# A change to a kernel

A Trainium2 kernel in raw Bass. Each change is traced through the code before it is run; then its result is given, and at the end why.

## The inputs

The reference program's inputs, by name, type and shape:

~~~text
x: float32 [16, 64, 512]
ctx_4096: float32 [16, 64, 512]
pos_BxS2: int32 [16, 64]
mask_BxSxS2_ik0: int32 [16, 64, 64]
mask_1x1xSxS2_ff0: float32 [1, 1, 64, 64]
g_xattn: float32 [2]
g_ffn: float32 [2]
L0_xattn_Wq: float32 [512, 4096]
L0_xattn_Wk: float32 [512, 1024]
L0_xattn_Wv: float32 [512, 1024]
L0_xattn_Wo: float32 [4096, 512]
L0_ffn_gate_w: float32 [16, 512]
L0_ffn_u: float32 [896, 512]
L0_ffn_g: float32 [896, 512]
L0_ffn_d: float32 [512, 896]
L1_xattn_Wq: float32 [4096, 512]
L1_xattn_Wk: float32 [1024, 512]
L1_xattn_Wv: float32 [1024, 512]
L1_xattn_Wo: float32 [512, 4096]
L1_xattn_q_norm_w: float32 [128]
L1_xattn_k_norm_w: float32 [128]
L1_ffn_A: float32 [4, 16, 512]
L1_ffn_B: float32 [4, 512, 16]
L1_ffn_Wr: float32 [4, 512]
~~~

## The kernel

This version passes the check below. Parts that the changes do not touch are left out, as marked.

~~~python
from contextlib import ExitStack
import concourse.bass as bass
import numpy as np
from concourse import mybir
P = 128
B, S, E = 16, 64, 512
T = B * S
NT = T // P
KC = E // P
H, G, D = 32, 8, 128
J = H // G
GB = 4
NB = G // GB
BW = GB * D
HALF = T // 2
PAIRS = NT // 2
JS = J * S
QT = HALF // 2
WD = 2 * D
W0 = 3
SC = PAIRS * JS
QB = 32
NQ = SC // QB
# ... lines 24 to 29 left out
RG = NX + FI
LX, LR, LO = 4, 16, 512
LM = LX * LR
LN = LM + LX
# ... lines 34 to 40 left out
FR = mybir.dt.float32r
# ... lines 42 to 50 left out
def build(nc, x, ctx_t, pos, mask0, mask1, gate_in, wq0, wq1, wk0, wk1, wv0, wv1, wo0, wo1, up_t, rglu_t, down_t,
# ... lines 52 to 54 left out
    class Stage:
        def __init__(self, name, again=None, earlier=None):
            self.name, self.made, self.earlier = name, again.made if again else {}, earlier or {}
        def __getitem__(self, what):
            if what not in self.made:
                self.made[what] = stack.enter_context(nc.semaphore(f"{self.name}_{what}"))
# ... lines 61 to 63 left out
    def alloc(where, *buffers):
        return [where.enter_context(nc.sbuf_tensor(n, shape, dt)) for n, shape, dt in buffers]
    with stack:
# ... lines 67 to 73 left out
        hT_hi, hT_lo = alloc(stack, ("hT_hi", [P, KC, T], FR), ("hT_lo", [P, KC, T], FR))
        with ExitStack() as a:
            wo_last_b1, = alloc(a, ("wo_last_b1", [P, 2, E], FR))
# ... lines 77 to 83 stand in the diff
            ("zero_b", [P, 1], F32))
        with ExitStack() as a:
# ... lines 86 to 91 left out
        mask_i, = alloc(stack, ("mask_i", [P, 2, PAIRS, 2, QB], I32))
        mask1_sb, qk_in, qk_w, _ = alloc(stack, ("mask1_sb", [P, 2, QB], F32), ("qk_in", [P, 2], F32), ("qk_w", [P, 1], F32),
# ... lines 94 to 106 left out
        with ExitStack() as a:
            _, l_lg, l_top, l_rep, l_ex, l_sum, l_rec, l_m, mT = alloc(
# ... lines 109 to 129 left out
        with ExitStack() as a:
            _, wo_last_a = alloc(a, ("pad_glu", [P, KC, RG], F32), ("wo_last_a", [P, 2, E], FR))
        with ExitStack() as a:
            _, sg, gu, hid = alloc(
                a, ("pad_gated", [P, 4, KC, P], F32), ("sg", [P, 2, FH], F32), ("gu", [P, 2, FH], F32),
                ("hid", [P, FI], F32))
        with ExitStack() as a:
            a_raw, b_raw, a_mean, gate_l = alloc(
                a, ("a_raw", [P, KC, LN], F32), ("b_raw", [P, LO], F32), ("a_mean", [P, LN], F32), ("gate_l", [P, 1], F32))
        with ExitStack() as a:
            _, t2_lo, t3_hi, t3_lo, s2_lo = alloc(
# ... lines 141 to 148 stand in the diff
            u_raw, = alloc(a, ("u_raw", [P, KC, FI], F32))
        with ExitStack() as here:
# ... lines 151 to 159 left out
            r_t, r_s, r_q = alloc(here, ("r_t", [P, SC // 2], F32), ("r_s", [P, NQ], F32), ("r_q", [P, NQ], F32))
# ... lines 161 to 163 left out
            kT, qT = alloc(here, ("kT", [P, 2, HALF], F32), ("qT", [P, 2, J, HALF], F32))
            with ExitStack() as a:
                q_t1, q_t2 = alloc(a, ("q_t1", [P, 2, HALF], F32), ("q_t2", [P, 2, HALF], F32))
            q_sq, _ = alloc(here, ("q_sq", [P, J, HALF], F32), ("pad_router", [P, 64], F32))
            mx_a, mx_c, sm_a, sm_c, p_rec = alloc(
# ... lines 169 to 175 stand in the diff
            dT_hi, dT_lo, _, uT_hi, uT_lo, hdT_hi, hdT_lo = alloc(
                here, ("dT_hi", [P, FT, E], FR), ("dT_lo", [P, FT, E], FR), ("pad_up", [P, T], F32), ("uT_hi", [P, KC, FI], FR),
# ... lines 178 to 194 left out
        ln_signals = {"sd": 2, "rs": 2} | dict.fromkeys(("stats", "moments", "normed", "transposed", "hi", "lo"), NT)
        att = [Stage("att")]
        att.append(Stage("att", att[0], att_signals))
        lns = [Stage("ln")]
# ... lines 199 to 220 left out
        def ln_sd(act, c, h, parts=HALVES):
            act.wait_ge(*c("moments", parts[h][1]))
            own = slice(*parts[h])
            nc.scalar.activation(ln_sd_sb[:, own], ln_mv[:, own, 1], ACT.Sqrt, bias=eps_ln[:, 0:1]).then_inc(c["sd"], 1)
        def ln_rs(dve, c, h, parts=HALVES):
            dve.wait_ge(*c("sd", h + 1))
            own = slice(*parts[h])
            nc.vector.reciprocal(ln_rs_sb[:, own], ln_sd_sb[:, own]).then_inc(c["rs"], 1)
        def ln_rs_act(act, c, h, parts=HALVES):
            act.wait_ge(*c("moments", parts[h][1]))
            own = slice(*parts[h])
            nc.scalar.activation(ln_sd_sb[:, own], ln_mv[:, own, 1], ACT.Ln, bias=eps_ln[:, 0:1]).then_inc(c["sd"], 1)
            act.wait_ge(*c("sd", h + 1))
            nc.scalar.activation(ln_rs_sb[:, own], ln_sd_sb[:, own], ACT.Exp, bias=zero_b[:, 0:1], scale=-0.5).then_inc(c["rs"], 1)
        def ln_norm(dve, c, i):
# ... lines 236 to 238 left out
                dve.wait_ge(*c("transposed", i - 1))
            nc.vector.tensor_scalar(ln_buf[:, i % 2, :], x_sb[:, i, :], ln_mv[:, i, 0:1], ln_rs_sb[:, i:i + 1],
# ... lines 241 to 250 stand in the diff
        def ln_high(act, c, i):
# ... lines 252 to 261 stand in the diff
            for i in range(PAIRS, NT):
                ln_low(dve, c, i)
# ... lines 264 to 270 left out
        def prep_sync(sp):
            c = prep
            for k in range(KC):
                sp.dma_start(kw_raw[0][:, k, :], wv0[0, :, k, :]).then_inc(kv[f"first{k}"], 16)
                sp.dma_start(c_raw[:, k, 0:HALF], ctx_t[0, k]).then_inc(c[f"ctx{k}"], 16)
            for k in range(KC):
                sp.dma_start(c_raw[:, k, HALF:T], ctx_t[1, k]).then_inc(c[f"ctx{KC + k}"], 16)
# ... lines 278 to 283 left out
        def prep_pool(pool):
# ... lines 285 to 289 left out
            nc.gpsimd.memset(eps_rms[:, :], D * EPS).then_inc(c["consts"], 1)
# ... lines 291 to 299 left out
        def prep_dve(dve):
# ... lines 301 to 306 left out
            nc.vector.tensor_tensor(pos_f[:, :], pos_f[:, :], pos_t[:, :], ALU.add).then_inc(c["pos_ok"], 1)
# ... lines 308 to 311 left out
            for m in range(2 * KC):
                k, half = m % KC, m // KC
                if half == 0:
                    dve.wait_ge(kv["w_hi"], k + 1)
                    nc.vector.tensor_tensor(kw_lo[0][:, k, :], kw_raw[0][:, k, :], kw_hi[0][:, k, :].bitcast(F32),
                                            ALU.subtract).then_inc(kv["w0_lo"], 1)
# ... lines 318 to 321 left out
                nc.vector.tensor_tensor(cT_lo[:, k, own], c_raw[:, k, own], cT_hi[:, k, own].bitcast(F32), ALU.subtract).then_inc(c["ctx_lo"], 1)
        def prep_act(act):
# ... lines 324 to 327 left out
            for m in range(2 * KC):
                k, half = m % KC, m // KC
                if half == 0:
                    act.wait_ge(kv[f"first{k}"], 16)
                    nc.scalar.activation(kw_hi[0][:, k, :], kw_raw[0][:, k, :], ACT.Copy).then_inc(kv["w_hi"], 1)
# ... lines 333 to 336 left out
                nc.scalar.activation(cT_hi[:, k, own], c_raw[:, k, own], ACT.Copy).then_inc(c["ctx_hi"], 1)
# ... lines 338 to 347 left out
        def tables_act(act, h):
            for kind in range(2):
                act.wait_ge(prep["tables_t"], 2 * h + kind + 1)
                nc.scalar.activation((cos_q, sin_q)[kind][:, h * HALF:(h + 1) * HALF], ps_b[2 + kind][:, :], ACT.Copy).then_inc(prep["tables"], 1)
# ... lines 352 to 440 left out
        def kv_pe(pe):
# ... lines 442 to 464 left out
            for n in range(LATE):
# ... lines 466 to 468 left out
                for i in range(NT) if n else range(4, NT):
# ... lines 470 to 478 left out
                    bank = kv_bank(n, i)
# ... lines 480 to 585 left out
        def kv_dve(dve):
            c = kv
            half_d = D // 2
            def rotate_key(cb, n, i):
                half = i % 2
                tok = slice(half * HALF, (half + 1) * HALF)
                bank = kv_banks[i % 4]
# ... lines 593 to 658 left out
        WOVEN_PARTS = ("a11", "s2", "s3", "a12", "s1", "a22", "s4")
        def woven_parts(name):
            rows, cols = {"a11": (0, 0), "a12": (1, 0), "s1": (0, 1), "a22": (1, 1)}.get(name, (0, 0))
# ... lines 662 to 669 left out
        def woven_high(act, gt, name):
            c = att[1]
            first = isinstance(gt, int) and gt == W0
# ... lines 673 to 684 left out
            f, hi, lo = woven_parts(name)
            nc.scalar.activation(hi, f, ACT.Copy).then_inc(c["woven_hi"], 1)
        def woven_low(pool, gt, name):
            c = att[1]
            pool.wait_ge(*c("woven_hi", 7 * (gt - W0) + WOVEN_PARTS.index(name) + 1))
            f, hi, lo = woven_parts(name)
            nc.gpsimd.tensor_tensor(lo, f, hi.bitcast(F32), ALU.subtract).then_inc(c["woven_lo"], 1)
# ... lines 692 to 706 left out
        def att_wq_low(pool, lay, g, j):
            c = att[lay]
            pool.wait_ge(*c("wq_hi", 4 * plain_turn(lay, g) + j + 1))
            nc.gpsimd.tensor_tensor(wq_lo[:, :, j * D:(j + 1) * D], wq_raw[:, :, j * D:(j + 1) * D],
                                    wq_hi[:, :, j * D:(j + 1) * D].bitcast(F32), ALU.subtract).then_inc(c["wq_lo"], 1)
# ... lines 712 to 745 left out
        def att_shift(eng, lay, u):
# ... lines 747 to 749 left out
            eng.tensor_tensor(sc, sc, wide(mx_c[:, :], QB), ALU.subtract).then_inc(c["s_shifted"], 1)
        def att_normalise(eng, lay, u):
# ... lines 752 to 754 left out
            eng.tensor_tensor(pr, pr, wide(p_rec[:, :], QB), ALU.mult).then_inc(c["p_normed"], 1)
        def att_probs_low(eng, lay, u):
            c = att[lay]
            eng.wait_ge(*c("p_hi", u + 1))
            eng.tensor_tensor(p_lo[:, :], turned_probs(lay, u)[:, :], p_hi[:, :].bitcast(F32), ALU.subtract).then_inc(c["p_lo"], 1)
        def att_sync(sp, lay):
# ... lines 761 to 763 left out
            def load_k(g, h):
                sp.dma_start(kT[:, h, :], kT_dram[lay, g, :, h * HALF:(h + 1) * HALF]).then_inc(c[f"k_in{h}"], 16)
# ... lines 766 to 841 left out
        def out_bank(u, t):
            late = isinstance(u, int) and u in (2 * G - 3, 2 * G - 2) and t == PAIRS - 1
# ... lines 844 to 850 left out
        def att_pe(pe, lay, beside):
            c = att[lay]
            def project(g, h, j):
# ... lines 854 to 863 left out
                else:
                    if (j == 0 and folded(u - 1) or j == 1) and not (isinstance(g, int) and u == 0):
                        pe.wait_ge(*c("ssq_t", u))
                    if j != 1 and not (isinstance(g, int) and n == 0):
                        pe.wait_ge(*c("q_rot", n if j == 0 else n - 1))
                bank = query_bank(lay, h, j)
# ... lines 870 to 873 left out
            def project_woven(g, h):
# ... lines 875 to 877 left out
                tok = [slice(h * HALF + a * QT, h * HALF + (a + 1) * QT) for a in range(2)]
                own = slice(h * QT, (h + 1) * QT)
                tokens = lambda rows, a: (hT_hi[:, 2 * rows:2 * rows + 2, tok[a]], hT_lo[:, 2 * rows:2 * rows + 2, tok[a]])
                mixed = lambda hi, lo: (hi[:, :, own], lo[:, :, own])
                def product(bank, name, right, first, last_one=False):
                    if h == 0:
                        turn = 7 * (g - W0) + WOVEN_PARTS.index(name) + 1
                        pe.wait_ge(*c("woven_hi", turn))
                        pe.wait_ge(*c("woven_lo", turn))
                    l_hi, l_lo = left[name]
                    r_hi, r_lo = right
                    for q in range(2):
                        for k in range(2):
                            col = slice(q * D, (q + 1) * D)
                            dst, closes = bank[:, q * QT:(q + 1) * QT], last_one and (q, k) == (1, 1)
                            nc.tensor.matmul(dst, l_hi[:, k, col], r_hi[:, k, :], start=first and (q, k) == (0, 0), stop=False, skip_group_check=True)
                            nc.tensor.matmul(dst, l_hi[:, k, col], r_lo[:, k, :], start=False, stop=False, skip_group_check=True)
                            last = nc.tensor.matmul(dst, l_lo[:, k, col], r_hi[:, k, :], start=False, stop=closes, skip_group_check=True)
# ... lines 896 to 902 stand in the diff
                pe.wait_ge(*c("s_turned", u))
                product(ps_h[0], "s3", mixed(t3_hi, t3_lo), True).then_inc(c["product"], 1)
                pe.wait_ge(*c("copied", 2 * n + 1))
                product(ps_q[0], "a12", tokens(1, 0), False, True).then_inc(c["q_done"], 1)
                product(ps_h[1], "s1", mixed(t1_hi, t1_lo), True).then_inc(c["q_done"], 1)
# ... lines 908 to 911 left out
            def folded_sums(u, h):
                halves = q_sq.rearrange("p j (t c q) -> p c t j q", t=PAIRS, c=4)
                for k in range(4):
                    for r in range(2):
                        rows, cols = fold_part(r)
                        last = nc.tensor.matmul(sums_bank(h + r)[k * QB:(k + 1) * QB, cols], ones[rows, 0:QB],
                                                halves[rows, k, r * PAIRS // 2:(r + 1) * PAIRS // 2], start=True, stop=True)
                last.then_inc(c["ssq"], 1)
            def square_sums(u, h):
# ... lines 921 to 923 left out
                for k in range(4):
                    last = nc.tensor.matmul(sums_bank(h)[k * QB:(k + 1) * QB, :], ones[:, 0:QB], squares[:, k], start=True, stop=True)
                last.then_inc(c["ssq"], 1)
            def score(u, h, g):
# ... lines 928 to 931 left out
                pe.wait_ge(*c(f"k_in{h}", 16 * (g + 1)))
                if not (isinstance(u, int) and u == 0):
# ... lines 934 to 939 stand in the diff
                        last = nc.tensor.matmul(ps_s[par * S:(par + 1) * S, t * JS:(t + 1) * JS], kT[:, h, b:b + S], qT[:, h, :, b:b + S],
                                                start=True, stop=True)
                last.then_inc(c["scored"], 1)
            def values(u, h, g):
# ... lines 944 to 954 left out
                by_half = lay and not closing and not (isinstance(u, int) and u == 0)
                for half in range(2):
                    if by_half:
# ... lines 958 to 960 left out
                    for tt in range(2):
                        t = 2 * half + tt
                        cols = slice(t * JS, (t + 1) * JS)
                        for n, (v_part, p_part) in enumerate(((v_hi, p_hi), (v_hi, p_lo), (v_lo, p_hi))):
                            for par in range(2):
                                rows = slice(par * S, (par + 1) * S)
# ... lines 967 to 973 left out
            def project_out(u, h, g, t, ahead=None):
# ... lines 975 to 980 left out
                for j in range(J):
                    hi, lo = wo_parts(lay, g, j)
                    bank = out_bank(u, t)[:, :]
# ... lines 984 to 989 left out
            def step(g, h, do_project, do_score, do_finish, next_wq):
# ... lines 991 to 1036 left out
                        project_out(up, h, g - 1, t, us + 1 if t == PAIRS - 1 else None)
                    return
# ... lines 1039 to 1044 stand in the diff
                    score(us, 1 - h, g if h else g - 1)
                    if do_finish and values_ahead(lay, g, h):
# ... lines 1047 to 1069 left out
            if lay == 0:
                pe.wait_ge(*lns[0]("lo", NT))
            else:
                pe.wait_ge(*lns[2]("lo", PAIRS))
# ... lines 1074 to 1102 left out
        def att_act(act, lay, beside):
            c = att[lay]
            def wo_high(g, j):
# ... lines 1106 to 1108 left out
                nc.scalar.activation(wo_parts(lay, g, j)[0], wo_raw[:, j, :], ACT.Copy).then_inc(c["wo_hi"], 1)
            def queries(u, h, j):
# ... lines 1111 to 1113 left out
                bank = query_bank(lay, h, j)
                nc.scalar.activation(q_sq[:, j, :], bank[:, :], ACT.Square).then_inc(c["q_sq"], 1)
                if isinstance(u, int) and (u, j) == (0, J - 1):
                    ln_high(act, lns[2], NT - 1)
                nc.scalar.activation(qT[:, h, j, :], bank[:, :], ACT.Copy).then_inc(c["q_rot"], 1)
            def norms(u):
# ... lines 1120 to 1151 stand in the diff
                                     scale=1.0 if lay else Q_SCALE).then_inc(c["p_exp"], 1)
            def probs_high(u):
# ... lines 1154 to 1156 left out
                nc.scalar.activation(p_hi[:, :], turned_probs(lay, u)[:, :], ACT.Copy).then_inc(c["p_hi"], 1)
            def out_high(u, n):
# ... lines 1159 to 1162 left out
                nc.scalar.activation(o_hi[:, 2 * half:2 * half + 2, :, par * S:(par + 1) * S],
                                     ps_b[n].rearrange("p (t j q) -> p t j q", t=2, j=J), ACT.Copy).then_inc(c["o_hi"], 1)
            def output_copy(u, t):
# ... lines 1166 to 1169 left out
                nc.scalar.activation(wo_raw[:, t, :], ps_b[t][:, :], ACT.Copy, scale=gates[:, lay:lay + 1]).then_inc(c["y_added"], 1)
            def woven_step(g, h, next_wq):
# ... lines 1172 to 1175 left out
                early, late = slice(0, QT), slice(QT, HALF)
# ... lines 1177 to 1181 left out
                nc.scalar.activation(qT[:, h, 0:2, late], heads(ps_q[0]), ACT.Copy).then_inc(c["copied"], 1)
# ... lines 1183 to 1193 left out
                nc.scalar.activation(qT[:, h, 0:2, early], heads(ps_q[0]), ACT.Copy).then_inc(c["q_rot"], J)
                act.wait_ge(*c("q_done", 4 * u + 2))
                nc.scalar.activation(q_sq[:, 2:4, late], heads(ps_h[1]), ACT.Copy).then_inc(c["copied"], 1)
# ... lines 1197 to 1217 left out
            def mixed_high(hi, f, turn):
                act.wait_ge(*c("t_f", turn))
                nc.scalar.activation(hi[:, :, :], f[:, :, :], ACT.Copy).then_inc(c["t_hi"], 1)
            def step(g, h, do_project, do_score, do_finish, next_wq):
                uq, us, up = 2 * g + h, 2 * g + h - 1, 2 * g + h - 2
# ... lines 1223 to 1254 left out
                for j in range(J):
# ... lines 1256 to 1266 left out
                    if do_project and lay:
                        if not (isinstance(g, int) and (g, h, j) == (1, 0, 0)):
                            queries(uq, h, j)
                        if isinstance(g, int) and (g, h) == (0, 0):
                            wo_high(0, j)
                        if isinstance(g, int) and (g, h) == (0, 0) and j in (1, 2):
# ... lines 1273 to 1278 stand in the diff
                        elif j == 2:
                            woven_high(act, W0, "s2")
                        elif j == 3:
                            woven_high(act, W0, "s3")
                            woven_high(act, W0, "a12")
# ... lines 1284 to 1288 left out
                    for j in range(J):
                        wo_high(G - 1, j)
# ... lines 1291 to 1304 stand in the diff
                if lay == 0 and before_closing(lay, g, h):
                    output_copy(up, 0)
# ... lines 1307 to 1311 left out
                if second_first_scores(lay, g, h):
                    lora_mean_act(act)
                    queries(uq + 1, 0, 0)
# ... lines 1315 to 1339 left out
        def att_pool(pool, lay):
            c = att[lay]
            def wo_low(g, j):
                pool.wait_ge(*c("wo_hi", 4 * g + j + 1))
                hi, lo = wo_parts(lay, g, j)
                nc.gpsimd.tensor_tensor(lo, wo_raw[:, j, :], hi.bitcast(F32), ALU.subtract).then_inc(c["wo_lo"], 1)
            def rotate(u, h, j):
                pool.wait_ge(*c("q_read", 4 * u + j + 1))
# ... lines 1348 to 1369 stand in the diff
                n = u - 2 * W0
                building = builds_woven(lay, g, next_wq)
                late = slice(QT, HALF)
                if h == 0:
                    for name in WOVEN_PARTS[4:]:
                        woven_low(pool, g, name)
                    for j in range(J):
                        wo_low(g - 1, j)
                elif building:
                    woven_low(pool, g + 1, "a11")
                att_shift(pool, lay, u - 1)
                pool.wait_ge(*c("copied", 2 * n + 2))
                pool.wait_ge(*c("joined", 4 * n + 2))
# ... lines 1383 to 1388 stand in the diff
                if h == 0 and not (isinstance(g, int) and g == G - 2):
                    woven_first_sum(pool, g + 1)
# ... lines 1391 to 1399 stand in the diff
                        att_wq_low(pool, lay, g + 1, j)
            def step(g, h, do_project, do_score, do_finish, next_wq):
                uq, us = 2 * g + h, 2 * g + h - 1
                if woven(lay, g):
                    woven_step(g, h, next_wq)
                    return
# ... lines 1406 to 1448 stand in the diff
                    if do_project and lay == 0:
                        rotate(uq, h, j)
                def split(wo, wq):
                    for j in wo if do_finish and h == 0 and not (isinstance(g, int) and g == 1) else ():
                        wo_low(g - 1, j)
                    for j in wq if next_wq else ():
                        att_wq_low(pool, lay, g + 1, j)
# ... lines 1456 to 1526 left out
            else:
                for t in range(PAIRS - 1):
# ... lines 1529 to 1531 left out
                    nc.gpsimd.tensor_tensor(x_sb[:, PAIRS + t, :], x_sb[:, PAIRS + t, :], wo_raw[:, t, :], ALU.add).then_inc(c["x_part"], 1)
                pool.wait_ge(*c("p_lo", 2 * G))
        def att_dve(dve, lay, beside):
# ... lines 1535 to 1554 left out
            def turn_sums(u, h):
                dve.wait_ge(*c("ssq", u + 1))
                if folded(u):
                    early, late = fold_part(0)[1], fold_part(1)[1]
                    nc.vector.transpose(r_t[:, early], sums_bank(h)[:, early])
                    nc.vector.transpose(r_t[:, late], sums_bank(h + 1)[:, late]).then_inc(c["ssq_t"], 1)
                else:
                    nc.vector.transpose(r_t[:, :], sums_bank(h)[:, :]).then_inc(c["ssq_t"], 1)
                if folded(u) or isinstance(u, int) and u == 2 * G - 1:
                    return
                dve.wait_ge(*c("ssq_t", u + 1))
                if not (isinstance(u, int) and u == 0):
                    dve.wait_ge(*c("r_ln", u))
                sums_of = r_t.rearrange("p (n q) -> p n q", q=QB)
                for k in range(4):
                    for qh in range(2):
                        src = 2 * (k // 2) + qh
                        last = nc.vector.tensor_copy(r_s[k * QB:(k + 1) * QB, qh * NQ // 2:(qh + 1) * NQ // 2],
                                                     sums_of[src * QB:(src + 1) * QB, :, 0])
                        if isinstance(u, int) and u < 2 and (k, qh) == (0, 0):
                            last.then_inc(c["q_fold"], 4)
                last.then_inc(c["ssq_all"], 1)
            def fold_squares(u, pair):
                js = slice(2 * pair, 2 * pair + 2)
                dve.wait_ge(*c("q_sq", 4 * u + 2 * pair + 2))
                for r in range(2):
                    own, tok = fold_part(r)
                    other = fold_part(1 - r)[0]
                    nc.vector.tensor_tensor(q_sq[own, js, tok], q_sq[own, js, tok], q_sq[other, js, tok], ALU.add).then_inc(c["q_fold"], 1)
                    dve.wait_ge(*c("q_fold", 4 * u + 2 * pair + r + 1))
            def fold_woven(u, r):
# ... lines 1586 to 1588 left out
                nc.vector.tensor_tensor(q_sq[own, :, tok], q_sq[own, :, tok], q_sq[other, :, tok], ALU.add).then_inc(c["q_fold"], 2)
            def scale_scores(u):
                dve.wait_ge(*c("r_q", u + 1))
# ... lines 1592 to 1594 left out
                nc.vector.tensor_tensor(sc, sc, factors, ALU.mult).then_inc(c["s_scaled"], 1)
# ... lines 1596 to 1600 left out
            def part_maxima(u):
                dve.wait_ge(*c("s_masked", u + 1))
                nc.vector.tensor_reduce(mx_a[:, :], s_sb.rearrange("p (n k) -> p n k", k=QB), AX, ALU.max).then_inc(c["mx_part"], 1)
# ... lines 1604 to 1609 left out
            def sums(u):
                dve.wait_ge(*c("p_exp", u + 1))
                nc.vector.tensor_reduce(sm_a[:, :], p_sb.rearrange("p (n k) -> p n k", k=QB), AX, ALU.add).then_inc(c["sm_part"], 1)
                dve.wait_ge(*c("sm_part", u + 1))
                with_other(sm_c, sm_a, ALU.add).then_inc(c["sm_all"], 1)
                dve.wait_ge(*c("sm_all", u + 1))
                nc.vector.reciprocal(p_rec[:, :], sm_c[:, :]).then_inc(c["p_rec"], 1)
            def turn_probs(u):
                dve.wait_ge(*c("p_normed", u + 1))
                if lay == 0 and isinstance(u, int) and u == 0:
                    dve.wait_ge(kv["v_late"], LATE_SPILLS)
                nc.vector.transpose(turned_probs(lay, u)[:, :], p_sb[:, :]).then_inc(c["p_turned"], 1)
            def out_low(u, n):
                half, par = divmod(n, 2)
                dve.wait_ge(*c("o_hi", 4 * u + n + 1))
                part = (slice(None), slice(2 * half, 2 * half + 2), slice(None), slice(par * S, (par + 1) * S))
                nc.vector.tensor_tensor(o_lo[part], ps_b[n].rearrange("p (t j q) -> p t j q", t=2, j=J),
                                        o_hi[part].bitcast(F32), ALU.subtract).then_inc(c["o_lo"], 1)
            def add_output(u, h, t):
                n = 4 * u + t
                dve.wait_ge(*c("y_done", n + 1))
                if not (isinstance(u, int) and u == 0):
                    dve.wait_ge(*c("y_added", 4 * u if not (isinstance(u, int) and u == 2 * G - 2) else 4 * u - 4))
                i = h * PAIRS + t
                if lay == 0 and isinstance(u, int) and u == 2 * G - 1 and t < PAIRS - 1:
                    dve.wait_ge(c["x_part"], t + 1)
                nc.vector.scalar_tensor_tensor(x_sb[:, i, :], out_bank(u, t)[:, :], gates[:, lay:lay + 1], x_sb[:, i, :],
                                               ALU.mult, ALU.add).then_inc(c["y_added"], 1)
            def woven_step(g, h):
                u, us, up = 2 * g + h, 2 * g + h - 1, 2 * g + h - 2
                n = u - 2 * W0
                heads = lambda bank: bank.rearrange("p (j t) -> p j t", j=2)
                early, late = slice(0, QT), slice(QT, HALF)
# ... lines 1643 to 1649 stand in the diff
                dve.wait_ge(*c("product", 3 * n + 2))
# ... lines 1651 to 1658 left out
                dve.wait_ge(*c("q_done", 4 * u + 3))
                joined(qT[:, h, 2:4, early], ps_h[0], part_b).then_inc(c["joined"], 1)
# ... lines 1661 to 1675 stand in the diff
                    return
                if woven(lay, g):
                    woven_step(g, h)
                    return
                def rotated(j):
                    if do_project and lay == 0:
                        rotate(uq, h, j)
                def end(t):
                    if do_finish:
                        add_output(up, h, t)
                if first_scores(lay, g, h):
# ... lines 1687 to 1690 left out
                    sums(us)
# ... lines 1692 to 1752 left out
                if lay and do_score:
                    folding = do_project and folded(uq)
# ... lines 1755 to 1759 left out
                    if folding:
                        fold_squares(uq, 0)
                    out_low(up, 2)
                    out_low(up, 3)
                    sums(us)
                    end(0)
                    end(1)
                    turn_probs(us)
                    if folding:
# ... lines 1769 to 1774 stand in the diff
                    out_low(up, 0)
                    out_low(up, 1)
# ... lines 1777 to 1785 left out
                if do_score:
                    sums(us)
                end(1)
                end(2)
                if do_score:
                    turn_probs(us)
# ... lines 1792 to 1894 left out
        def split_parts(m):
            w, n = splits[m]
            raw, hi, lo = {"g": (g_raw, gT_hi, gT_lo), "u": (u_raw, uT_hi, uT_lo), "d": (d_raw, dT_hi, dT_lo)}[w]
# ... lines 1898 to 1903 left out
        def split_high(act, m):
# ... lines 1905 to 1915 left out
            raw, hi, lo = split_parts(m)
            nc.scalar.activation(hi, raw, ACT.Copy).then_inc(moe["w_hi"], 1)
        def split_low(pool, m):
            pool.wait_ge(moe["w_hi"], m + 1)
            raw, hi, lo = split_parts(m)
            nc.gpsimd.tensor_tensor(lo, raw, hi.bitcast(F32), ALU.subtract).then_inc(moe["w_lo"], 1)
# ... lines 1922 to 1928 left out
        def moe_pe(pe):
            c = moe
            def up(i, r, half, between=None):
                if i > 0:
                    pe.wait_ge(c["gu"], 2 * i + half - 1)
                if half == 0:
                    pe.wait_ge(*lns[1]("lo", i + 1))
# ... lines 1936 to 1953 left out
            def hidden_t(i):
                pe.wait_ge(c["hid"], 2 * i + 2)
                if i == 0:
                    pe.wait_ge(*lns[1]("lo", NT))
# ... lines 1958 to 1995 left out
            def first_turns():
                pe.wait_ge(c["hdT_lo"], 2 * (NT - 1))
                ln_turn(pe, lns[2], 0)
# ... lines 1999 to 2004 stand in the diff
            ln_turn(pe, lns[2], 3)
            down(NT - 2, 0, last_hidden_t)
            down(NT - 1, 1)
        def moe_act(act):
            c = moe
            def logits(i, r):
# ... lines 2011 to 2013 left out
                nc.scalar.activation(x_lg[:, r, :], ps_q[0][:, 0:NX], ACT.Copy).then_inc(c["x_lg"], 1)
            def tanh(i, r):
                act.wait_ge(c["x_mid"], i + 1)
                nc.scalar.activation(x_th[:, r, :], x_lg[:, r, :], ACT.Tanh, bias=x_mid[:, r:r + 1]).then_inc(c["x_th"], 1)
            def silu(i, half):
# ... lines 2019 to 2021 left out
                own = slice(NX, NX + FH) if half == 0 else slice(0, FH)
                nc.scalar.activation(sg[:, half, :], ps_q[half][:, own], ACT.Silu, bias=zero_b[:, 0:1]).then_inc(c["silu"], 1)
            def hidden_hi(i):
                for b, (n0, n1) in enumerate(((0, 4), (4, FT))):
# ... lines 2026 to 2029 left out
                    nc.scalar.activation(last_hidden(hT_hi, n0, n1) if own_home else hdT_hi[:, n0:n1, :], ps_h[b][:, 0:(n1 - n0) * P].rearrange("p (n t) -> p n t", t=P),
                                         ACT.Copy).then_inc(c["hdT_hi"], 1)
# ... lines 2032 to 2057 left out
            tanh(NT - 1, 1)
            hidden_hi(NT - 2)
# ... lines 2060 to 2065 stand in the diff
            ln_sd(act, lns[2], 1)
        def moe_pool(pool):
# ... lines 2068 to 2092 left out
        def moe_dve(dve):
            c = moe
            def route(i, r):
# ... lines 2096 to 2100 left out
                nc.vector.scalar_tensor_tensor(x_mid[:, r:r + 1], x_top[:, r, 0:1], x_top[:, r, 1:2], half_less[:, 0:1], ALU.add, ALU.mult).then_inc(c["x_mid"], 1)
# ... lines 2102 to 2108 left out
                nc.vector.scalar_tensor_tensor(x_w[:, r, :], x_th[:, r, :], 1.0, x_at[:, r, :], ALU.add, ALU.mult).then_inc(c["x_w"], 1)
# ... lines 2110 to 2115 left out
            def hidden_lo(i):
                for b, (n0, n1) in enumerate(((0, 4), (4, FT))):
                    dve.wait_ge(c["hdT_hi"], 2 * i + b + 1)
                    hi, lo = hdT_hi[:, n0:n1, :], hdT_lo[:, n0:n1, :]
                    if isinstance(i, int) and i == NT - 1:
                        hi, lo = last_hidden(hT_hi, n0, n1), last_hidden(hT_lo, n0, n1)
                    nc.vector.tensor_tensor(lo, ps_h[b][:, 0:(n1 - n0) * P].rearrange("p (n t) -> p n t", t=P),
                                            hi.bitcast(F32), ALU.subtract).then_inc(c["hdT_lo"], 1)
            def add_output(i, r):
                dve.wait_ge(c["down"], i + 1)
                xi = x_sb[:, bass.ds(i, 1), :].rearrange("p o e -> p (o e)")
                nc.vector.scalar_tensor_tensor(xi, ps_b[2 + r][:, :], gates[:, 2:3], xi, ALU.mult, ALU.add).then_inc(c["x_added"], 1)
# ... lines 2128 to 2196 left out
        def lora_mean_act(act):
            act.wait_ge(lora["a_sum"], 1)
            nc.scalar.activation(a_mean[:, :], ps_b[0][:, 0:LN], ACT.Copy, scale=-1.0 / E).then_inc(lora["a_mean"], 1)
        def lora_center(pool):
            pool.wait_ge(lora["a_mean"], 1)
            nc.gpsimd.tensor_tensor(a_raw[:, :, :], a_raw[:, :, :], a_mean[:, :].unsqueeze(1).to_broadcast([P, KC, LN]), ALU.add).then_inc(lora["a_c"], 1)
# ... lines 2203 to 2211 left out
        def lora_mid(pe, i):
# ... lines 2213 to 2215 left out
            bank = mid_banks[i // PAIRS]
# ... lines 2217 to 2225 left out
                (lora_turn if kind == "turn" else lora_mid)(nc.tensor, int(i))
# ... lines 2227 to 2256 left out
        def lora_pe(pe):
# ... lines 2258 to 2265 left out
            def deltas(h):
                pe.wait_ge(c["m_T"], h + 1)
                for pair in range(2):
# ... lines 2269 to 2271 left out
                    for part in range(2):
                        rows = slice(part * LM, (part + 1) * LM)
# ... lines 2274 to 2306 left out
        def lora_dve(dve):
# ... lines 2308 to 2338 left out
            def add_output(i):
                dve.wait_ge(c["delta"], i + 1)
                nc.vector.tensor_tensor(x_sb[:, i, :], delta_bank(i)[:, :], x_sb[:, i, :], ALU.add).then_inc(c["x_added"], 1)
# ... lines 2342 to 2374 left out
        def _(sp):
# ... lines 2376 to 2382 left out
        def _(pool):
# ... lines 2384 to 2389 left out
        def _(act):
# ... lines 2391 to 2397 left out
        def _(pe):
# ... lines 2399 to 2404 left out
        def _(dve):
# ... lines 2406 to 2450 left out
~~~

## The check

Each version is built for the chip and then run in the instruction-level simulator with its race detector on. The run must end, and the outputs must be finite and agree with the reference within bounds. A version can fail by a data race, a semaphore race, a deadlock, NaN or inf, wrong values, a read of memory that it has not written, or a refusal by the build. The simulator fills memory that was never written with NaN and refuses most reads of bytes that still belong to an earlier tile.

## Change 1, to the kernel above

~~~diff
--- before.py
+++ after.py
@@ -77,7 +77,7 @@
         with ExitStack() as a:
             t4_hi, t4_lo = alloc(a, ("t4_hi", [P, 2, HALF], FR), ("t4_lo", [P, 2, HALF], FR))
         with ExitStack() as a:
-            _, t4_f = alloc(a, ("pad_t4", [P, 2, HALF], F32), ("t4_f", [P, 2, HALF], F32))
+            b21_f, t4_f = alloc(a, ("b21_f", [P, 2, HALF], F32), ("t4_f", [P, 2, HALF], F32))
         cos_q, sin_q, ident, ones, gates_in, gates, eps_ln, eps_rms, zero_b = alloc(
             stack, ("cos_q", [P, T], F32), ("sin_q", [P, T], F32), ("ident", [P, P], F32), ("ones", [P, P], F32),
             ("gates_in", [P, 4], F32), ("gates", [P, 4], F32), ("eps_ln", [P, 1], F32), ("eps_rms", [P, 1], F32),
@@ -141,8 +141,8 @@
                 a, ("pad_adapters", [P, KC * LN + LO + LN + 4], F32), ("t2_lo", [P, 2, HALF], FR), ("t3_hi", [P, 2, HALF], FR),
                 ("t3_lo", [P, 2, HALF], FR), ("s2_lo", [P, 2, WD], FR))
         with ExitStack() as a:
-            _, t2_f, t3_t, t3_f = alloc(
-                a, ("pad_adapters_f", [P, KC * LN + LO + LN + 4], F32), ("t2_f", [P, 2, HALF], F32), ("t3_t", [P, 2, HALF], F32),
+            _, t2_f, _, t3_f = alloc(
+                a, ("pad_adapters_f", [P, KC * LN + LO + LN + 4], F32), ("t2_f", [P, 2, HALF], F32), ("pad_t3", [P, 2, HALF], F32),
                 ("t3_f", [P, 2, HALF], F32))
         alloc(stack, ("region_second", [P, 4 * KC * P + 4 * FH + FI], F32))
         with ExitStack() as a:
@@ -169,7 +169,7 @@
                 here, ("mx_a", [P, NQ], F32), ("mx_c", [P, NQ], F32), ("sm_a", [P, NQ], F32),
                 ("sm_c", [P, NQ], F32), ("p_rec", [P, NQ], F32))
             with ExitStack() as a:
-                t1_t, t1_f = alloc(a, ("t1_t", [P, 2, HALF], F32), ("t1_f", [P, 2, HALF], F32))
+                _, t1_f, b11_f = alloc(a, ("pad_t1", [P, 2, HALF], F32), ("t1_f", [P, 2, HALF], F32), ("b11_f", [P, 2, HALF], F32))
             t1_hi, t1_lo, t2_hi, s2_hi = alloc(here, ("t1_hi", [P, 2, HALF], FR), ("t1_lo", [P, 2, HALF], FR),
                                                ("t2_hi", [P, 2, HALF], FR), ("s2_hi", [P, 2, WD], FR))
         with ExitStack() as here:
@@ -241,10 +241,18 @@
                                     ALU.subtract, ALU.mult).then_inc(c["normed"], 1)
         def ln_bank(c, i):
             return ps_b[1] if c is lns[2] and i == NT - 1 else ps_h[i % 2]
+        def mixed_columns(i):
+            first = i // PAIRS * QT + i % 2 * P
+            return slice(first, first + P)
+        def mixed_bank_free(pe, i):
+            late = i // PAIRS * 2 + i % 2
+            pe.wait_ge(*((att[1]["t_hi"], late + 1) if i % PAIRS < 2 else (att[1]["t_f"], 2 * late + 2)))
         def ln_turn(pe, c, i):
             pe.wait_ge(*c("normed", i + 1))
             if i >= 2:
                 pe.wait_ge(*c("lo", i - 1))
+                if c is lns[2]:
+                    mixed_bank_free(pe, i - 2)
             for k in range(KC):
                 last = nc.tensor.transpose(ln_bank(c, i)[:, k * P:(k + 1) * P], ln_buf[:, i % 2, k * P:(k + 1) * P], ident[:, :])
             last.then_inc(c["transposed"], 1)
@@ -252,10 +260,23 @@
             act.wait_ge(*c("transposed", i + 1))
             nc.scalar.activation(hT_hi[:, :, i * P:(i + 1) * P], ln_bank(c, i).rearrange("p (k t) -> p k t", k=KC),
                                  ACT.Copy).then_inc(c["hi"], 1)
+        def mixed_front(act, i):
+            c = lns[2]
+            own, bank = mixed_columns(i), ln_bank(c, i).rearrange("p (k t) -> p k t", k=KC)
+            act.wait_ge(*c("lo", i + 1))
+            nc.scalar.activation(b11_f[:, :, own], bank[:, 0:2, :], ACT.Copy)
+            nc.scalar.activation(b21_f[:, :, own], bank[:, 2:4, :], ACT.Copy).then_inc(att[1]["t_hi"], 1)
         def ln_low(dve, c, i):
             dve.wait_ge(*c("hi", i + 1))
             nc.vector.tensor_tensor(hT_lo[:, :, i * P:(i + 1) * P], ln_bank(c, i).rearrange("p (k t) -> p k t", k=KC),
                                     hT_hi[:, :, i * P:(i + 1) * P].bitcast(F32), ALU.subtract).then_inc(c["lo"], 1)
+            if c is lns[2] and i % PAIRS >= 2:
+                own, bank = mixed_columns(i), ln_bank(c, i).rearrange("p (k t) -> p k t", k=KC)
+                late = i // PAIRS * 2 + i % 2
+                dve.wait_ge(att[1]["t_hi"], late + 1)
+                nc.vector.tensor_tensor(t1_f[:, :, own], bank[:, 0:2, :], b11_f[:, :, own], ALU.subtract).then_inc(att[1]["t_f"], 1)
+                dve.wait_ge(att[1]["t_f"], 2 * late + 1)
+                nc.vector.tensor_tensor(t2_f[:, :, own], bank[:, 2:4, :], t1_f[:, :, own], ALU.subtract).then_inc(att[1]["t_f"], 1)
         def ln_second(dve, c):
             for i in range(PAIRS, NT):
                 ln_norm(dve, c, i)
@@ -896,7 +917,7 @@
                     return last
                 pe.wait_ge(*c("ssq_t", u))
                 if h == 0:
-                    pe.wait_ge(*c("t_hi", 4))
+                    pe.wait_ge(*c("t_hi", 8))
                     pe.wait_ge(*c("t_lo", 4))
                 product(ps_q[0], "a11", tokens(0, 0), True).then_inc(c["product"], 1)
                 product(ps_q[1], "s2", mixed(t2_hi, t2_lo), True, True).then_inc(c["product"], 1)
@@ -934,6 +955,8 @@
                     pe.wait_ge(*c("s_turned", u))
                 elif lay:
                     pe.wait_ge(*lns[2]("lo", NT - 1))
+                    mixed_bank_free(pe, NT - 3)
+                    mixed_bank_free(pe, NT - 2)
                 for t in range(PAIRS):
                     for par in range(2):
                         b = (2 * t + par) * S
@@ -1039,6 +1062,7 @@
                 at_first = lay and isinstance(g, int) and (g, h) == (0, 0)
                 if second_first_scores(lay, g, h):
                     pe.wait_ge(*lns[2]("lo", NT))
+                    mixed_bank_free(pe, NT - 1)
                 if do_project:
                     project(g, h, 0)
                 if do_score and lay == 0:
@@ -1120,32 +1144,25 @@
                 if folded(u):
                     act.wait_ge(*c("ssq_t", u + 1))
                     act.wait_ge(*c("s_scaled", u))
-                    logarithms_by_quadrant().then_inc(c["r_ln"], 1)
+                    copies_by_quadrant()
                 else:
                     act.wait_ge(*c("ssq_all", u + 1 if u < 2 else u - 11))
                     if u:
                         act.wait_ge(*c("s_scaled", u))
-                    nc.scalar.activation(r_q[:, :], r_s[:, :], ACT.Ln, bias=eps_rms[:, 0:1]).then_inc(c["r_ln"], 1)
+                nc.scalar.activation(r_q[:, :], r_s[:, :], ACT.Ln, bias=eps_rms[:, 0:1]).then_inc(c["r_ln"], 1)
                 act.wait_ge(*c("r_ln", u + 1))
                 nc.scalar.activation(r_q[:, :], r_q[:, :], ACT.Exp, bias=zero_b[:, 0:1], scale=-0.5).then_inc(c["r_q"], 1)
-            def logarithms_by_quadrant():
-                sums_of = r_t.rearrange("p (n q) -> p n q", q=QB)
-                for k in range(4):
-                    for qh in range(2):
-                        src = 2 * (k // 2) + qh
-                        rows = slice(k * QB, (k + 1) * QB)
-                        last = nc.scalar.activation(r_q[rows, qh * NQ // 2:(qh + 1) * NQ // 2], sums_of[src * QB:(src + 1) * QB, :, 0],
-                                                    ACT.Ln, bias=eps_rms[rows, 0:1])
-                return last
-            def sums_by_quadrant(u):
-                act.wait_ge(*c("ssq_t", u + 1))
+            def copies_by_quadrant():
                 sums_of = r_t.rearrange("p (n q) -> p n q", q=QB)
                 for k in range(4):
                     for qh in range(2):
                         src = 2 * (k // 2) + qh
                         last = nc.scalar.activation(r_s[k * QB:(k + 1) * QB, qh * NQ // 2:(qh + 1) * NQ // 2],
                                                     sums_of[src * QB:(src + 1) * QB, :, 0], ACT.Copy)
-                last.then_inc(c["ssq_all"], 1)
+                return last
+            def sums_by_quadrant(u):
+                act.wait_ge(*c("ssq_t", u + 1))
+                copies_by_quadrant().then_inc(c["ssq_all"], 1)
             def exponentials(u):
                 act.wait_ge(*c("s_shifted", u + 1))
                 nc.scalar.activation(p_sb[:, :], s_sb[:, :], ACT.Exp, bias=zero_b[:, 0:1],
@@ -1273,6 +1290,8 @@
                             ln_high(act, lns[2], PAIRS + 2 * j - 2)
                             if j == 1:
                                 ln_high(act, lns[2], PAIRS + 1)
+                                mixed_front(act, PAIRS)
+                                mixed_front(act, PAIRS + 1)
                     if builds_woven(lay, g, next_wq):
                         if j == 1:
                             woven_high(act, W0, "a11")
@@ -1291,14 +1310,14 @@
                 if builds_woven(lay, g, next_wq):
                     for name in ("s1", "a22", "s4"):
                         woven_high(act, W0, name)
-                    mixed_high(t2_hi, t2_f, 8)
                     mixed_high(t4_hi, t4_f, 10)
                 elif next_wq:
                     att_wq_high(act, lay, g + 1, 3)
                 if lay and isinstance(g, int) and (g, h) == (1, 1):
-                    mixed_high(t1_hi, t1_f, 3)
+                    mixed_high(t1_hi, t1_f, 8)
+                    mixed_high(t2_hi, t2_f, 10)
                 if lay and isinstance(g, int) and (g, h) == (2, 0):
-                    mixed_high(t3_hi, t3_f, 6)
+                    mixed_high(t3_hi, t3_f, 9)
                 if last_step(lay, g, h):
                     sums_by_quadrant(us + 1)
                     norms(us + 1)
@@ -1348,22 +1367,8 @@
                 if isinstance(u, int) and (u, j) == (0, 0):
                     pool.wait_ge(kv["k_spilled"], 16 * KEY_SPILLS[4])
                 nc.gpsimd.tensor_tensor(qT[:, h, j, :], q_t1[:, j % 2, :], q_t2[:, j % 2, :], ALU.add).then_inc(c["q_rot"], 1)
-            quarters = lambda t, rows, a: t[:, 2 * rows:2 * rows + 2, :].rearrange("p k (h a t) -> p k h a t", h=2, a=2)[:, :, :, a, :].bitcast(F32)
-            by_half = lambda t: t.rearrange("p k (h t) -> p k h t", h=2)
-            def mixed_first(f, t, l, r):
-                pool.wait_ge(*lns[2]("lo", NT))
-                nc.gpsimd.tensor_tensor(by_half(f), quarters(hT_hi, *l), quarters(hT_hi, *r), ALU.subtract).then_inc(c["t_f"], 1)
-                nc.gpsimd.tensor_tensor(by_half(t), quarters(hT_lo, *l), quarters(hT_lo, *r), ALU.subtract).then_inc(c["t_f"], 1)
-            def mixed_joined(f, t, turn):
-                pool.wait_ge(*c("t_f", turn - 1))
-                nc.gpsimd.tensor_tensor(f[:, :, :], f[:, :, :], t[:, :, :], ALU.add).then_inc(c["t_f"], 1)
-            def mixed_next(f, l, r, turn, before):
-                pool.wait_ge(*c("t_f", before))
-                nc.gpsimd.tensor_tensor(by_half(f), quarters(hT_hi, *l), by_half(r), ALU.subtract).then_inc(c["t_f"], 1)
-                pool.wait_ge(*c("t_f", turn - 1))
-                nc.gpsimd.tensor_tensor(by_half(f), by_half(f), quarters(hT_lo, *l), ALU.add).then_inc(c["t_f"], 1)
             def mixed_low(lo, hi, f, turn):
-                pool.wait_ge(*c("t_hi", turn))
+                pool.wait_ge(*c("t_hi", 4 + turn))
                 nc.gpsimd.tensor_tensor(lo[:, :, :], f[:, :, :], hi[:, :, :].bitcast(F32), ALU.subtract).then_inc(c["t_lo"], 1)
             def woven_step(g, h, next_wq):
                 u = 2 * g + h
@@ -1383,6 +1388,7 @@
                 nc.gpsimd.tensor_tensor(qT[:, h, 2:4, late], qT[:, h, 2:4, late], q_sq[:, 2:4, late], ALU.add).then_inc(c["c22_made"], 1)
                 if h and building:
                     woven_last_sum(pool, g + 1)
+                    woven_low(pool, g + 1, "s2")
                 elif next_wq:
                     att_wq_low(pool, lay, g + 1, 0)
                 att_normalise(pool, lay, u - 1)
@@ -1391,9 +1397,8 @@
                     pool.wait_ge(*c("p_lo", u))
                     woven_next_sums(pool, g + 1)
                 elif building:
-                    woven_low(pool, g + 1, "s2")
+                    woven_low(pool, g + 1, "s3")
                     pool.wait_ge(*c("p_lo", u))
-                    woven_low(pool, g + 1, "s3")
                     woven_low(pool, g + 1, "a12")
                 elif next_wq:
                     for j in range(1, J):
@@ -1406,43 +1411,40 @@
                 if second_opening(lay, g, h):
                     att_normalise(pool, lay, us)
                     pool.wait_ge(*c("p_lo", us + 1))
-                    mixed_first(t1_f, t1_t, (0, 1), (0, 0))
+                    pool.wait_ge(*c("t_f", 8))
+                    nc.gpsimd.tensor_tensor(t3_f[:, :, :], t2_f[:, :, :], b11_f[:, :, :], ALU.subtract).then_inc(c["t_f"], 1)
+                    nc.gpsimd.tensor_tensor(t4_f[:, :, :], b21_f[:, :, :], t2_f[:, :, :], ALU.subtract).then_inc(c["t_f"], 1)
                     return
                 if lay and isinstance(g, int) and (g, h) == (1, 1):
                     att_wq_low(pool, lay, 2, 0)
                     att_wq_low(pool, lay, 2, 1)
                     att_shift(pool, lay, us)
-                    mixed_joined(t1_f, t1_t, 3)
+                    att_wq_low(pool, lay, 2, 2)
                     att_normalise(pool, lay, us)
-                    att_wq_low(pool, lay, 2, 2)
+                    att_wq_low(pool, lay, 2, 3)
                     pool.wait_ge(*c("p_lo", us + 1))
-                    att_wq_low(pool, lay, 2, 3)
-                    mixed_first(t3_f, t3_t, (1, 1), (0, 1))
+                    mixed_low(t1_lo, t1_hi, t1_f, 1)
+                    mixed_low(t2_lo, t2_hi, t2_f, 2)
                     return
                 if lay and isinstance(g, int) and (g, h) == (2, 0):
                     for j in range(J):
                         wo_low(1, j)
                     att_shift(pool, lay, us)
-                    mixed_joined(t3_f, t3_t, 6)
                     att_normalise(pool, lay, us)
                     woven_first_sum(pool, W0)
                     pool.wait_ge(*c("p_lo", us + 1))
-                    mixed_next(t2_f, (1, 1), t1_f, 8, 3)
+                    mixed_low(t3_lo, t3_hi, t3_f, 3)
                     woven_next_sums(pool, W0)
                     return
                 if builds_woven(lay, g, next_wq):
-                    mixed_low(t1_lo, t1_hi, t1_f, 1)
                     woven_low(pool, W0, "a11")
                     att_shift(pool, lay, us)
                     woven_last_sum(pool, W0)
-                    mixed_next(t4_f, (1, 0), t2_f, 10, 8)
+                    woven_low(pool, W0, "s2")
                     att_normalise(pool, lay, us)
-                    woven_low(pool, W0, "s2")
+                    woven_low(pool, W0, "s3")
                     pool.wait_ge(*c("p_lo", us + 1))
-                    mixed_low(t3_lo, t3_hi, t3_f, 2)
-                    mixed_low(t2_lo, t2_hi, t2_f, 3)
                     mixed_low(t4_lo, t4_hi, t4_f, 4)
-                    woven_low(pool, W0, "s3")
                     woven_low(pool, W0, "a12")
                     return
                 def added(j):
@@ -1643,7 +1645,6 @@
                 part_b, part_d = qT[:, h, 0:2, late], qT[:, h, 2:4, late]
                 def joined(out, bank, part):
                     return nc.vector.tensor_tensor(out, heads(bank), part, ALU.add)
-                turn_sums(us, 1 - h)
                 turn_scores(us, 1 - h)
                 scale_scores(us)
                 dve.wait_ge(*c("copied", 2 * n + 1))
@@ -1661,15 +1662,18 @@
                 out_low(up, 2)
                 dve.wait_ge(*c("q_done", 4 * u + 4))
                 joined(part_b, ps_h[1], part_b).then_inc(c["joined"], 1)
+                sums(us)
                 out_low(up, 3)
-                sums(us)
                 add_output(up, h, 0)
+                turn_probs(us)
                 fold_woven(u, 0)
-                turn_probs(us)
                 fold_woven(u, 1)
                 att_probs_low(dve, lay, us)
-                for t in range(1, PAIRS):
-                    add_output(up, h, t)
+                add_output(up, h, 1)
+                add_output(up, h, 2)
+                if not (isinstance(g, int) and h):
+                    turn_sums(u, h)
+                add_output(up, h, 3)
             def step(g, h, do_project, do_score, do_finish, next_wq):
                 uq, us, up = 2 * g + h, 2 * g + h - 1, 2 * g + h - 2
                 if before_closing(lay, g, h):
@@ -1769,6 +1773,8 @@
                         fold_squares(uq, 1)
                     att_probs_low(dve, lay, us)
                     end(2)
+                    if isinstance(g, int) and (g, h) == (W0 - 1, 1):
+                        turn_sums(uq, h)
                     end(3)
                     return
                 if do_finish:
@@ -1999,6 +2005,8 @@
                 ln_turn(pe, lns[2], 1)
             def last_hidden_t():
                 pe.wait_ge(*lns[2]("lo", PAIRS))
+                mixed_bank_free(pe, PAIRS - 2)
+                mixed_bank_free(pe, PAIRS - 1)
                 hidden_t(NT - 1)
             up(NT - 1, 1, 1, first_turns)
             ln_turn(pe, lns[2], 2)
@@ -2060,6 +2068,9 @@
             silu(NT - 1, 1)
             for i in range(PAIRS):
                 ln_high(act, lns[2], i)
+                if i == 1:
+                    mixed_front(act, 0)
+                    mixed_front(act, 1)
             hidden_hi(NT - 1)
             for j in range(J):
                 att_wq_high(act, 1, 0, j)
~~~

### Trace

1. Hunks in order.
- Allocation: `pad_t4` becomes `b21_f`, `t3_t` becomes a pad, `t1_t` becomes a pad and `b11_f` is added.
- LN helpers: `mixed_columns`, `mixed_bank_free`, `mixed_front`; `ln_turn` gains a wait and `ln_low` gains two subtractions (`t_hi`, `t_f`, banks of `ln_bank`).
- PE: `t_hi` target 4 becomes 8; extra bank waits in `score`, `step` and `last_hidden_t`.
- ACT `norms`: `logarithms_by_quadrant` is removed; `copies_by_quadrant` writes `r_s`, then one Ln reads `r_s`.
- ACT: `mixed_front` calls and new turns 8, 10, 9, 10 for `mixed_high`.
- Pool: the old mixing helpers go, two subtractions make `t3_f` and `t4_f`, and the lows move.
- DVE: `turn_sums` moves from the start of a woven step to the end of the step before; other woven work is reordered.

2. Algebra and columns. With NT = 8, PAIRS = 4, QT = 256, `mixed_columns` gives columns 0:128 for i = 0 and 2, 128:256 for 1 and 3, 256:384 for 4 and 6, 384:512 for 5 and 7. Each late tile thus meets its early tile. t1 = b12 - b11, t2 = b22 - t1, t3 = t2 - b11 = b22 - b12, t4 = b21 - t2. The removed code made `t1` from (0,1) minus (0,0), `t3` from (1,1) minus (0,1), `t2` from (1,1) minus t1 and `t4` from (1,0) minus t2. The results are the same apart from rounding.

3. Counts of `t_hi` and `t_f`. ACT calls `mixed_front` for 0, 1, 4, 5, so `t_hi` reaches 1 to 4. DVE at i = 2, 3, 6, 7 has late = 0, 1, 2, 3 and waits `late + 1`, which is the matching early tile. DVE raises `t_f` twice per late tile, to 8; Pool waits 8 and adds 9 (`t3_f`) and 10 (`t4_f`). Then t1 to t4 highs give `t_hi` 5, 6, 7, 8, and `mixed_low` waits `4 + turn` for turns 1 to 4 in the same order. PE's wait of 8 covers all. DVE's second subtraction reads its own `t1_f` after `dve.wait_ge(att[1]["t_f"], 2 * late + 1)`. Counts close.

4. Could a bank be overwritten while a new reader uses it? `ln_turn(i)` waits for tile i-2: for i = 2, `t_hi` 1; i = 4, `t_f` 2; i = 5, `t_f` 4; i = 6, `t_hi` 3; i = 7, `t_hi` 4. Later users of the last banks wait through the additions in `last_hidden_t`, `score` and `step`. ACT and DVE could also meet in a bank. `mixed_front` waits `lo` i+1, so DVE has finished that tile. No circle shows: `mixed_front(0)` needs `ln_low(0)`, which needs only `ln_high(0)`, issued earlier.

5. Aliases. `b21_f` and `t4_f` lie where `t4_hi` and `t4_lo` lie; `t4_hi` is written after `t_f` 10, when `b21_f` has been read. `b11_f` is the third 4 KiB block and so lies under `t2_hi`; that too is written after `t_f` 10. `t2_lo` lies over `t2_f` and `t3_lo` over `t3_f`, with in-place subtraction. `t3_hi` lies on the pad.
These buffers are now written from the end of the expert stage on, so the older tenants matter. `cos_q` and `sin_q` start where `b21_f` and `t4_f` start; the rotations printed run under `lay == 0`, before the experts. For `b11_f` and `t1_f` against the `dT`/`uT`/`hdT` buffers the sizes of the lines before `r_t` are left out, and so is the owner of the 8 KiB under `pad_gated`, where `t2_f` (bytes 3424 to 7520) lies. Those stay open.

6. `norms(u)` for a folded u. What orders `copies_by_quadrant()` against the Ln after it? The new sequence on ACT is:
`copies_by_quadrant()` with eight `nc.scalar.activation(r_s[...], sums_of[...], ACT.Copy)`, its result discarded, so no increment;
then `nc.scalar.activation(r_q[:, :], r_s[:, :], ACT.Ln, bias=eps_rms[:, 0:1]).then_inc(c["r_ln"], 1)`.
No wait stands between. The waits before the copies, `ssq_t` u+1 and `s_scaled` u, are satisfied without these copies. The Ln reads all of `r_s`, 128 partitions by 32 columns, written by the eight copies just in front: a read after write through SBUF on one engine.

7. Is FIFO issue enough to close that? The Trainium skill's VectorE page says a same-engine read-after-write without a semaphore reads stale values, and it names a ScalarE accumulator output used as the next op's scale as another case. For a plain ScalarE stream operand the skill gives no separate measurement, but queue order is issue order, not landing of data.
The kernel treats ACT like this elsewhere: Ln then Exp is parted by `act.wait_ge(*c("r_ln", u + 1))`, and `ln_rs_act` waits `sd` between its Ln and Exp. The unfolded branch waits `ssq_all`, which `sums_by_quadrant` raises on its last copy. The removed `logarithms_by_quadrant` read `r_t`, written by DVE, under the `ssq_t` wait; it never needed `r_s`. The refactoring brought in the dependence on `r_s` and left its increment out of the folded branch. Nothing closes this.

8. Is that branch reached? `folded(u)` guards `fold_squares` in layer 1, and `turn_sums` returns early for a folded u and leaves the quadrant work to ACT. The branch therefore runs at the folded steps, and on every schedule the two accesses are unordered.

9. `turn_sums` moved. For (g, h) = (2, 1) the added call does u = 5, which the start of woven step u = 6 did before. In woven steps the call for u stands before `add_output(up, h, 3)`; PE issues `project_out(..., us + 1 if t == PAIRS - 1 else None)`, so PE's waits for the squares of u travel with t = 3. `r_t` of u-1 has been read by then, because `scale_scores(us)` waited `r_q`. The skip `isinstance(g, int) and h` fits a peeled last g; how the g loop is peeled is left out, so a missing turn at another integer g cannot be excluded.

10. Pool order. `woven_low` keeps a11, s2, s3, a12 in order. `mixed_low` for t4 waits `t_hi` 8, raised after the woven highs on ACT, none of which the printed lines make wait for t4's low. This closes.

11. Weighing. The mixing, its counts and its bank waits hold. The certain fault is the unordered write and read of `r_s` on ACT in the folded branch of `norms`; the open overlaps in step 5 would be data races too if their accesses are unordered, and the loop peeling in step 9 is only a possible hang. The forecast is that the race detector reports `r_s`, between the quadrant copies and the logarithm.

Verdict before the run: it fails with a data race (chance of passing: 8 in 100).

### Result

The version failed with a data race.

~~~text
RaceCondition: Single-core race (core 0)
READ(r_s) without proper synchronization with prior op WRITE(r_s) which is Activation instruction #447, but this READ is only synchronized with Activation instructions through #446.
Prior Instruction I-2011 : ACT Activation wait:S[att_s_scaled]>=2 out=[dt.float32@r_s_set:[[32, 32], [1, 16]]] in=[dt.float32@r_t_set:[[512, 32], [32, 16]], 0, 1, 0] func=ActivationFunctionType.Copy 
Current Instruction I-2019 : ACT Activation out=[dt.float32@r_q_set:[[32, 128], [1, 32]]] in=[dt.float32@r_s_set:[[32, 128], [1, 32]], dt.float32@eps_rms_set:[[1, 128], [1, 1]], 1, 0] func=ActivationFunctionType.Ln  update:S[att_r_ln]++1
~~~

## Trying a fix

Step 6 already found this fault. Activation #447, I-2011, is a Copy of `copies_by_quadrant()` into `r_s`; the Ln, I-2019, reads all of it while synchronized only through #446. A repair can count the last copy and wait on it. `ssq_all` already does so for `sums_by_quadrant`, so its later targets must include the folded turns.

~~~diff
--- before.py
+++ after.py
@@ -1145,7 +1145,8 @@
                     act.wait_ge(*c("ssq_t", u + 1))
                     act.wait_ge(*c("s_scaled", u))
-                    copies_by_quadrant()
+                    copies_by_quadrant().then_inc(c["ssq_all"], 1)
+                    act.wait_ge(*c("ssq_all", u + 1))
                 else:
-                    act.wait_ge(*c("ssq_all", u + 1 if u < 2 else u - 11))
+                    act.wait_ge(*c("ssq_all", u + 1))
                     if u:
                         act.wait_ge(*c("s_scaled", u))
~~~

The last copy now raises `ssq_all`, and the Ln waits for it. The old target `u - 11` implies folded turns 2 to 13; counting them makes every target `u + 1`. DVE's raise for turn 14 follows `r_ln` 14, hence the folded waits, so no increment races. A left-out wait on `ssq_all` with the old count would break this. The aliases of step 5 and the peeling of step 9 remain open, now that the first race no longer hides them. Chance of passing: 77 in 100.

The patched version passed the check.

The pass confirms that counting the last copy and waiting for it before the Ln closes the race on `r_s`, and that every `ssq_all` target then adds up. It is a cure; all it gives up is issuing the Ln before the last copy completes. Taking folded turns as 2 to 13 was inferred from `u - 11`, since the body of `folded` is left out. The patched version was not run on a chip.

## Why change 1 failed

The rule comes from the message and the code: on ScalarE, the engine here, the checker takes a read as ordered with an earlier compute write on the same engine only through a synchronisation that covers the write.

In the passing kernel `logarithms_by_quadrant` read `r_t` directly, written by DVE and awaited through `ssq_t`, so the folded branch had no ACT-to-ACT dependence on `r_s`.

On a chip, harm is likely (not run). The Trainium skill's VectorE page measures stale same-engine reads on DVE, and for a ScalarE accumulator output used as scale; the case here is a plain ScalarE copy. The most exposed copy is the last, directly before the Ln.

The trace in hindsight. Step 6 decided it: the copies' result is discarded and no wait precedes the Ln. Its count of eight copies and 128 by 32 elements recounts correctly.

Step 7 says of the unfolded branch "`ssq_all`, which `sums_by_quadrant` raises on its last copy". The printed `turn_sums` on DVE raises it for unfolded u other than 2 * G - 1 = 15; `sums_by_quadrant` serves the last, so the step's sentence holds for that turn only.

Step 8 rested on the left-out body of `folded`; the message, naming the copies' shape and the Ln, confirms that the branch runs. Step 5's open overlaps and step 9's possible hang stand unchanged in the patched version, so for the simulator they are settled.

To carry over. When a change makes an engine read a buffer that the same engine wrote before, as when one step is split into copies into a scratch tensor and a read of it, check that a wait or an explicit drain before the read covers the last of those writes. If the change adds an increment to a semaphore for this, recount every wait target on that semaphore.
